# Four-segment cross-attention with output projection, bias and residual

A Trainium2 kernel in raw Bass, and a series of changes to it. Each change is traced through the code, then its result is given.

The kernel walks 32 groups of four batches, with a prologue that loads and splits weights and projects the small segments for all groups at once. TensorE transposes inputs, projects q, k and v, forms scores, multiplies by values and projects the output. ScalarE and VectorE evacuate PSUM, take maxima, exponentials and normalisations, and GPSIMD makes the remaining bf16 parts, merges segments and adds the bias. Queries and keys are split into three bf16 parts in `parts`, stored to DRAM scratch, and reloaded stacked into `q_st` and `k_st`, while the sync engine issues every DMA. Each engine runs its own program, and counting semaphores with values computed from group, batch and part numbers order every reuse of a buffer.

## The inputs

The reference program's inputs, by name, type and shape:

~~~text
x: float32 [128, 128, 320]
ctx_2048: float32 [128, 128, 512]
L0_xattn_to_q_w: float32 [320, 320]
L0_xattn_to_k_w: float32 [512, 320]
L0_xattn_to_v_w: float32 [512, 320]
L0_xattn_to_k_object_w: float32 [512, 320]
L0_xattn_to_v_object_w: float32 [512, 320]
L0_xattn_to_k_others_w: float32 [512, 320]
L0_xattn_to_v_others_w: float32 [512, 320]
L0_xattn_to_k_ip_w: float32 [512, 320]
L0_xattn_to_v_ip_w: float32 [512, 320]
L0_xattn_to_out_w: float32 [320, 320]
L0_xattn_to_out_b: float32 [320]
~~~

## The kernel

This version passes the check below.

~~~python
import concourse.bass as bass
from concourse import mybir
from contextlib import ExitStack
B, S, T = 128, 128, 128
C, CA = 320, 512
H = 20
D = C // H
SEGS = [(0, 77), (77, 81), (81, 85), (85, 128)]
NSEG = len(SEGS)
SCALE = 1.0 / float(D) ** 0.5
P = 128
NB = 4
G = B // NB
QH = 4
NQ = H // QH
NPAIR = NB // 2
SLOTS = 6
Q_PART = [0, 0, 0, 1, 1, 2]
K_PART = [0, 1, 2, 0, 1, 0]
KS = SLOTS * D
HM = H // 2
WS = 24
RM = 2 * NSEG
W = D + 1
CK = CA // P
MKV = 2 * C // P
CT = C - 2 * P
SMALL = [1, 2]
LARGE = [0, 3]
SA, SE = SEGS[SMALL[0]][0], SEGS[SMALL[-1]][1]
NSM = SE - SA
WIDE = {0: (0, SA + SA % 2), 3: (SE - SE % 2, T)}
JOBS = ([("ctx", b) for b in range(NB)] + [("kv", m) for m in range(MKV)] + [("x", b) for b in range(NB)]
        + [("q", m) for m in range(3)] + [("v", b) for b in range(NB)])
JOB_AT = [33, 35, 37, 39] + [1, 3, 5, 7, 8] + [9, 11, 13, 14] + [16, 18, 20] + [22, 24, 26, 28]
EARLY = NB
NJ = len(JOBS)
SMALL_JOBS = len(SMALL) * (NB + MKV)
SPLITS = [("kv", 0), ("kv", 1), ("kv", 2), ("q", 0), ("q", 1), ("q", 2)]
NSP = len(SPLITS)
PR = 3
OT_AT, Y_AT = [2, 3, 3, 3], [3, 4, 4, 4]
MT_AT = 4
MAX_AT = [0, 0, 1, 2, 3]
def job_no(kind, i):
    return JOBS.index((kind, i))
def jobs_at(g, pos, half):
    found = [(g + 2 if n < EARLY else g + 1, n) for n in range(NJ) if JOB_AT[n] == 2 * pos + half]
    return [(gg, n) for gg, n in found if not isinstance(gg, int) or gg < G]
def jobs_before(g, n):
    return SMALL_JOBS + g * NJ + n
def v_seg_pieces():
    pieces = []
    for s, (a, e) in enumerate(SEGS):
        while a < e:
            n = e - a if e - a < 16 else 16 * ((e - a) // 16)
            pieces.append((s, a, n))
            a += n
    return pieces
N_VD = len(v_seg_pieces())
VR = (H - 1) * W + WS + 1
def split_rows(n):
    return CT if SPLITS[n][1] == 2 else P
def xattn_kernel(nc: bass.Bass, x, ctx_in, wq, wk, wv, wko, wvo, wkt, wvt, wki, wvi, wo, bo, shift_rows, out):
    fp32 = mybir.dt.float32
    fp32r = mybir.dt.float32r
    bf16 = mybir.dt.bfloat16
    ALU = mybir.AluOpType
    ACT = mybir.ActivationFunctionType
    AX = mybir.AxisListType
    q_scr = nc.dram_tensor("q_scratch", [G, 3, C, NB * S], bf16, kind="Internal").ap()
    k_scr = nc.dram_tensor("k_scratch", [G, 3, C, NB * T], bf16, kind="Internal").ap()
    small_scr = nc.dram_tensor("small_scratch", [G, P, MKV * NB * NSM], fp32, kind="Internal").ap()
    with ExitStack() as stack:
        def sb(name, shape, dt=fp32):
            return stack.enter_context(nc.sbuf_tensor(name, shape, dt))
        def bank(name):
            return stack.enter_context(nc.psum_tensor(name, [P, 512], fp32))
        def sem(name):
            return stack.enter_context(nc.semaphore(name))
        x_in = sb("x_in", [P, NB, C])
        x_park = sb("x_park", [P, C])
        x_res = sb("x_res", [P, NB, C])
        c_in = sb("c_in", [P, NB, CA])
        aT = [sb(f"aT{i}", [P, CK, NB, S], fp32r) for i in range(2)]
        vT = sb("vT", [P, 3, NB, T])
        w_kv = [sb(f"w_kv{i}", [P, len(LARGE), CK, 2 * C], fp32r) for i in range(2)]
        w_q = [sb(f"w_q{i}", [P, 3, 3 * P], fp32r) for i in range(2)]
        w_o = [sb(f"w_o{i}", [P, 3, C], fp32r) for i in range(2)]
        small = sb("small", [P, MKV, NB, NSM])
        bias = sb("bias", [P, C])
        ident = sb("ident", [P, P])
        zero = sb("zero", [P, 1])
        ident_b = sb("ident_b", [P, P], bf16)
        shift_w = sb("shift_w", [P, HM, T], bf16)
        parts = sb("parts", [P, PR, 3, NB * S], bf16)
        rest = sb("rest", [P, 2, NB * S])
        shift_f = rest[0:HM * RM, :, :].rearrange("p a n -> p (a n)")[:, 0:HM // 2 * T]
        q_all = sb("q_all", [P, NPAIR * H * 2 * S], bf16)
        k_all = sb("k_all", [P, NPAIR * H * 2 * T], bf16)
        q_st, k_st = ([t[:, i * H * 2 * S:(i + 1) * H * 2 * S].rearrange("p (h b n) -> p h b n", h=H, b=2)
                       for i in range(NPAIR)] for t in (q_all, k_all))
        m_seg = sb("m_seg", [P, H, NSEG])
        nm = sb("nm", [P, H, 2, NSEG], bf16)
        mT = sb("mT", [P, 2, 2, S], bf16)
        pT = sb("pT", [P, 2, QH, S])
        v_new = sb("v_new", [P, NPAIR, 2, H, W])
        v_all = sb("v_all", [P, NPAIR * 2 * NSEG * VR])
        v_seg = [v_all[:, i * 2 * NSEG * VR:(i + 1) * 2 * NSEG * VR]
                 .rearrange("p (b a w) -> p b a w", b=2, a=NSEG) for i in range(NPAIR)]
        rl = sb("rl", [P, QH, NSEG, 1])
        o_seg = sb("o_seg", [P, 2, NSEG, H, D])
        o = sb("o", [P, C])
        oT = [sb(f"oT{i}", [P, 3, S], fp32r) for i in range(2)]
        y = sb("y", [P, 2, C])
        w_small = q_all[:, :].bitcast(fp32).rearrange("p (s k c) -> p s k c", s=len(SMALL), k=CK)
        w_large = k_all[:, :].bitcast(fp32).rearrange("p (s k c) -> p s k c", s=len(LARGE), k=CK)
        wq_raw = v_all[:, 0:3 * C].rearrange("p (k c) -> p k c", k=3)
        wo_raw = v_all[:, 3 * C:6 * C].rearrange("p (k c) -> p k c", k=3)
        small_all = v_all[:, 0:G * MKV * NB * NSM].rearrange("p (g m b t) -> p g m b t", g=G, m=MKV, b=NB)
        o_seg_flat = o_seg[:, :, :, :, :].rearrange("p b a h d -> p (b a h d)")
        cT_small = o_seg_flat[:, 0:CK * NB * P].rearrange("p (k t b) -> p k t b", k=CK, t=NB)
        max_ps = [bank(f"max_ps{i}") for i in range(2)]
        sc_ps = [bank(f"sc_ps{i}") for i in range(2)]
        pv_ps = [bank(f"pv_ps{i}") for i in range(2)]
        job_ps = bank("job_ps")
        tail_ps = bank("tail_ps")
        mT_ps = max_ps[1][:, :].bitcast(bf16)
        w_loaded = sem("w_loaded")
        w_small_loaded = sem("w_small_loaded")
        consts_made = sem("consts_made")
        shift_loaded = sem("shift_loaded")
        consts_cast = sem("consts_cast")
        x_loaded = sem("x_loaded")
        c_loaded = sem("c_loaded")
        w_hi_made = sem("w_hi_made")
        w_lo_made = sem("w_lo_made")
        hi_made = sem("hi_made")
        oT_hi_made = sem("oT_hi_made")
        small_stored = sem("small_stored")
        small_loaded = sem("small_loaded")
        pads_made = sem("pads_made")
        v_cleared = sem("v_cleared")
        job_filled = sem("job_filled")
        job_freed = sem("job_freed")
        part1_made = sem("part1_made")
        part2_made = sem("part2_made")
        part3_made = sem("part3_made")
        parts_stored = [sem(f"parts_stored{i}") for i in range(PR)]
        stack_loaded = [sem(f"stack_loaded{i}") for i in range(NPAIR)]
        v_seg_loaded = [sem(f"v_seg_loaded{i}") for i in range(NPAIR)]
        max_filled = sem("max_filled")
        max_reduced = sem("max_reduced")
        nm_hi_made = sem("nm_hi_made")
        nm_made = sem("nm_made")
        mT_filled = sem("mT_filled")
        mT_copied = sem("mT_copied")
        sc_filled = sem("sc_filled")
        exp_done = sem("exp_done")
        pv_filled = sem("pv_filled")
        rl_made = sem("rl_made")
        normalised = sem("normalised")
        o_two_made = sem("o_two_made")
        o_made = sem("o_made")
        oT_filled = sem("oT_filled")
        oT_copied = sem("oT_copied")
        y_filled = sem("y_filled")
        y_made = sem("y_made")
        x_res_made = sem("x_res_made")
        x_parked = sem("x_parked")
        v_head_copied = sem("v_head_copied")
        y_stored = [sem(f"y_stored{i}") for i in range(2)]
        block = stack.enter_context(nc.Block())
        def after(eng, s, value):
            if not isinstance(value, int) or value > 0:
                eng.wait_ge(s, value)
        def groups(eng, body):
            body(0)
            with eng.Fori(1, G - 2) as g:
                body(g)
            body(G - 2)
            body(G - 1)
        def is_last(g):
            return isinstance(g, int) and g == G - 1
        CASTS = 2
        HC = HM // CASTS
        FIRST_JOBS = [(0, n) for n in range(NJ)] + [(1, n) for n in range(EARLY)]
        seg_w = [(wk, wv), (wko, wvo), (wkt, wvt), (wki, wvi)]
        N_W = 2 * len(LARGE) + 2 * 2 + 1
        W_SPLITS = [(w_large, [t[:, :, :, :] for t in w_kv]),
                    (wq_raw[:, 0:2, :], [t[:, 0:2, 0:C] for t in w_q]),
                    (wq_raw[P - CT:P, 2, :], [t[P - CT:P, 2, 0:C] for t in w_q]),
                    (wo_raw[:, 0:2, :], [t[:, 0:2, :] for t in w_o]),
                    (wo_raw[P - CT:P, 2, :], [t[P - CT:P, 2, :] for t in w_o])]
        @block.sync
        def _(sp):
            def load_c(g):
                sp.wait_ge(job_filled, SMALL_JOBS - MKV if isinstance(g, int) and g == 0 else jobs_before(g - 1, NB))
                sp.dma_start(c_in[:, :, :], ctx_in[bass.ts(g, NB)].rearrange("b t c -> t b c")).then_inc(c_loaded, 16)
            def load_small(g):
                if not (isinstance(g, int) and g == 0):
                    sp.wait_ge(job_filled, jobs_before(g - 1, NB + MKV))
                sp.dma_start(small[:, :, :, :].rearrange("p m b t -> p (m b t)"), small_scr[g]).then_inc(small_loaded, 16)
            def load_x(g):
                sp.dma_start(x_in[:, :, :], x[bass.ts(g, NB)].rearrange("b s c -> s b c")).then_inc(x_loaded, 16)
            def store_parts(g, n):
                kind, m = SPLITS[n]
                r = split_rows(n)
                scr = q_scr if kind == "q" else k_scr
                sp.wait_ge(part3_made, g * NSP + n + 1)
                sp.dma_start(scr[g, :, m * P:m * P + r, :].rearrange("a c n -> c a n"),
                             parts[0:r, n % PR, :, :]).then_inc(parts_stored[n % PR], 16)
            def load_stack(g, h, st, scr, part, stored):
                for i in range(PR):
                    sp.wait_ge(parts_stored[i], (g * (NSP // PR) + (stored + PR - 1 - i) // PR) * 16)
                after(sp, sc_filled, (g * NB + 2 * h + 2 - NB) * NQ)
                for i in range(SLOTS):
                    sp.dma_start(st[h][i * D:(i + 1) * D, :, :, :].rearrange("d h b n -> d h (b n)"),
                                 scr[g, part[i], :, h * 2 * S:(h + 1) * 2 * S]
                                 .rearrange("(h d) n -> d h n", d=D)).then_inc(stack_loaded[h], 16)
            def load_k(g, h):
                load_stack(g, h, k_st, k_scr, K_PART, 3)
            def load_q(g, h):
                load_stack(g, h, q_st, q_scr, Q_PART, NSP)
            def load_v_seg(g, h):
                sp.wait_ge(v_cleared, 1)
                sp.wait_ge(job_freed, jobs_before(g, job_no("v", 2 * h + 1) + 1))
                after(sp, pv_filled, (g * NB + 2 * h + 2 - NB) * NQ)
                for s, a, n in v_seg_pieces():
                    sp.dma_start(v_seg[h][a:a + n, :, s, 0:H * W],
                                 v_new[a:a + n, h, :, :, :].rearrange("t b h w -> t b (h w)"))\
                      .then_inc(v_seg_loaded[h], 16)
            def store_y(b, parity):
                sp.wait_ge(y_made, b + 1)
                sp.dma_start(out[b], y[:, parity, :]).then_inc(y_stored[parity], 16)
            def load_small_c(i):
                a, e = SEGS[SMALL[i]]
                after(sp, job_filled, i * (NB + MKV) - MKV)
                sp.dma_start(c_in[:, :, :], ctx_in[:, a:e, :]).then_inc(c_loaded, 16)
            def load_w(w_raw, segs):
                for i, s in enumerate(segs):
                    loaded = w_small_loaded if segs is SMALL else w_loaded
                    for at, w in zip((0, C), seg_w[s]):
                        sp.dma_start(w_raw[:, i, :, at:at + C], w.rearrange("(k p) c -> p k c", p=P)).then_inc(loaded, 16)
            load_small_c(0)
            load_w(w_small, SMALL)
            load_w(w_large, LARGE)
            for w_sb, w in ((wq_raw, wq), (wo_raw, wo)):
                sp.dma_start(w_sb[:, 0:2, :], w[0:2 * P, :].rearrange("(k p) c -> p k c", p=P)).then_inc(w_loaded, 16)
                sp.dma_start(w_sb[P - CT:P, 2, :], w[2 * P:C, :]).then_inc(w_loaded, 16)
            sp.dma_start(bias[:, :], bo.rearrange("(a c) -> a c", a=1).broadcast_to((P, C))).then_inc(w_loaded, 16)
            load_x(0)
            for n in range(CASTS):
                after(sp, consts_cast, n)
                sp.dma_start(shift_f, shift_rows[:, n * HC * T:(n + 1) * HC * T]).then_inc(shift_loaded, 16)
            load_small_c(1)
            load_c(0)
            sp.wait_ge(job_freed, SMALL_JOBS)
            sp.dma_start(small_scr.rearrange("g p n -> p g n"),
                         small_all.rearrange("p g m b t -> p g (m b t)")).then_inc(small_stored, 16)
            sp.wait_ge(small_stored, 16)
            load_small(0)
            for n in range(3):
                store_parts(0, n)
            load_c(1)
            load_k(0, 0)
            for n in range(3, NSP):
                store_parts(0, n)
            load_q(0, 0)
            load_small(1)
            load_v_seg(0, 0)
            def body(g):
                begun = not (isinstance(g, int) and g == 0)
                more = not is_last(g)
                load_k(g, 1)
                load_q(g, 1)
                if more:
                    sp.wait_ge(x_res_made, (g + 1) * NB - 1)
                    sp.wait_ge(x_parked, g + 1)
                    load_x(g + 1)
                load_v_seg(g, 1)
                if not (isinstance(g, int) and g >= G - 2):
                    load_c(g + 2)
                if begun:
                    store_y(g * NB - 2, 0)
                if more:
                    for n in range(2):
                        store_parts(g + 1, n)
                if begun:
                    store_y(g * NB - 1, 1)
                if more:
                    store_parts(g + 1, 2)
                    if not (isinstance(g, int) and g == G - 2):
                        load_small(g + 2)
                if more:
                    for n in range(3, NSP):
                        store_parts(g + 1, n)
                store_y(g * NB, 0)
                if more:
                    load_k(g + 1, 0)
                    load_q(g + 1, 0)
                store_y(g * NB + 1, 1)
                if more:
                    load_v_seg(g + 1, 0)
            body(0)
            with sp.Fori(1, G - 2) as g:
                body(g)
            body(G - 2)
            body(G - 1)
            store_y(B - 2, 0)
            store_y(B - 1, 1)
            for i in range(2):
                sp.wait_ge(y_stored[i], 16 * B // 2)
        @block.gpsimd
        def _(pool):
            pool.memset(ident[:, :], 0.0).then_inc(consts_made, 1)
            pool.memset(ident_b[:, :], 0.0).then_inc(consts_made, 1)
            for t in w_q:
                pool.memset(t[:, :, C:3 * P].bitcast(fp32), 0.0).then_inc(consts_made, 1)
            pool.memset(v_new[:, :, :, :, :], 1.0).then_inc(consts_made, 1)
            pool.memset(zero[:, :], 0.0).then_inc(consts_made, 1)
            pool.memset(mT[:, :, :, :], 0.0).then_inc(consts_made, 1)
            pool.memset(shift_w[:, :, :], 0.0).then_inc(consts_made, 1)
            pool.wait_ge(consts_made, 8)
            for m in (ident, ident_b):
                pool.affine_select(out=m[:, :], in_=m[:, :], compare_op=ALU.not_equal, fill=1.0, base=0,
                                   pattern=[[-1, P]], channel_multiplier=1).then_inc(consts_made, 1)
            def split(g, n):
                r = split_rows(n)
                kind, m = SPLITS[n]
                src, dst = rest[0:r, n % 2, :], parts[0:r, n % PR, :, :]
                pool.wait_ge(job_freed, jobs_before(g, job_no(kind, m) + 1))
                after(pool, parts_stored[n % PR], (g * (NSP // PR) + n // PR) * 16)
                pool.tensor_tensor(dst[:, 1, :], src, zero[0:r, :].broadcast_to((r, NB * S)), ALU.add)\
                    .then_inc(part2_made, 1)
                pool.wait_ge(part2_made, g * NSP + n + 1)
                pool.tensor_tensor(dst[:, 2, :], src, dst[:, 1, :], ALU.subtract).then_inc(part3_made, 1)
            def add_bias(g, s):
                if s < NB - 1:
                    pool.wait_ge(x_loaded, (g + 1) * 16)
                else:
                    pool.wait_ge(x_parked, g + 1)
                after(pool, y_made, g * NB + s + 1 - NB)
                pool.tensor_tensor(x_res[:, s, :], x_in[:, s, :] if s < NB - 1 else x_park[:, :], bias[:, :], ALU.add)\
                    .then_inc(x_res_made, 1)
            def park(g):
                pool.wait_ge(x_loaded, (g + 1) * 16)
                after(pool, x_res_made, g * NB)
                pool.tensor_tensor(x_park[:, :], x_in[:, NB - 1, :], zero[:, :].broadcast_to((P, C)), ALU.add)\
                    .then_inc(x_parked, 1)
            def merge(b, parity):
                pool.wait_ge(normalised, (b + 1) * NQ)
                v = o_seg[:, parity, :, :, :].rearrange("p a h d -> p a (h d)")
                pool.tensor_tensor(v[:, 0:2, :], v[:, 0:2, :], v[:, 2:4, :], ALU.add).then_inc(o_two_made, 1)
                pool.wait_ge(o_two_made, b + 1)
                after(pool, oT_filled, b)
                pool.tensor_tensor(o[:, :], v[:, 0, :], v[:, 1, :], ALU.add).then_inc(o_made, 1)
            pool.wait_ge(job_filled, SMALL_JOBS)
            pool.wait_ge(w_lo_made, len(W_SPLITS))
            for i, t in enumerate((q_all, k_all)):
                pool.memset(t[KS:P, :], 0.0).then_inc(pads_made, 1)
                pool.wait_ge(pads_made, i + 1)
            pool.wait_ge(small_stored, 16)
            pool.memset(v_all[:, :], 0.0).then_inc(v_cleared, 1)
            pool.wait_ge(w_loaded, 16 * N_W)
            for n in range(NSP):
                split(0, n)
            for s in range(2):
                add_bias(0, s)
            def body(g):
                for s in range(NB):
                    b = g * NB + s
                    if s == 0:
                        add_bias(g, 2)
                        park(g)
                    if s == 1:
                        add_bias(g, 3)
                    if s >= 2 and not is_last(g):
                        add_bias(g + 1, s - 2)
                    if s or not (isinstance(g, int) and g == 0):
                        merge(b - 1, (s - 1) % 2)
                    if not is_last(g):
                        for n in range(NSP):
                            if JOB_AT[job_no(*SPLITS[n])] // (2 * NQ) == s:
                                split(g + 1, n)
            groups(pool, body)
            merge(B - 1, 1)
        @block.scalar
        def _(act):
            def evacuate(g, n):
                kind, i = JOBS[n]
                act.wait_ge(job_filled, jobs_before(g, n + 1))
                if kind == "ctx":
                    act.activation(aT[0][:, :, i, :], job_ps[:, :].rearrange("p (k t) -> p k t", k=CK), ACT.Copy)\
                       .then_inc(hi_made, 1)
                elif kind == "x":
                    act.activation(aT[0][:, 0:3, i, :], job_ps[:, 0:3 * S].rearrange("p (k t) -> p k t", k=3), ACT.Copy)\
                       .then_inc(hi_made, 1)
                elif kind == "v":
                    if i % 2 == 0:
                        after(act, v_seg_loaded[i // 2], g * 16 * N_VD)
                    if isinstance(g, int) and g == 0:
                        act.wait_ge(consts_made, 10)
                    act.activation(v_new[:, i // 2, i % 2, :, 0:D], job_ps[:, 0:C].rearrange("p (h d) -> p h d", d=D),
                                   ACT.Copy).then_inc(job_freed, 1)
                elif kind == "kv" and i > 2:
                    act.activation(vT[:, i - 2, :, :], job_ps[:, :].rearrange("p (b t) -> p b t", b=NB), ACT.Copy)\
                       .then_inc(job_freed, 1)
                else:
                    if (kind, i) == ("kv", 2):
                        act.activation(vT[CT:P, 0, :, :], job_ps[CT:P, :].rearrange("p (b t) -> p b t", b=NB), ACT.Copy)\
                           .then_inc(v_head_copied, 1)
                    m = SPLITS.index((kind, i))
                    r = split_rows(m)
                    after(act, parts_stored[m % PR], (g * (NSP // PR) + m // PR) * 16)
                    act.activation(parts[0:r, m % PR, 0, :], job_ps[0:r, :], ACT.Copy).then_inc(part1_made, 1)
            def copy_mT(b, parity):
                act.wait_ge(mT_filled, b + 1)
                after(act, sc_filled, (b - 1) * NQ)
                act.activation(mT[0:HM * RM, parity, :, :], mT_ps[0:HM * RM, 0:2 * S].rearrange("p (a s) -> p a s", a=2),
                               ACT.Copy).then_inc(mT_copied, 1)
            act.wait_ge(consts_made, 10)
            act.wait_ge(w_loaded, 16 * N_W)
            for raw, w_parts in W_SPLITS:
                act.activation(w_parts[0], raw, ACT.Copy).then_inc(w_hi_made, 1)
            for i in range(len(SMALL)):
                for n in range(NB + MKV):
                    act.wait_ge(job_filled, i * (NB + MKV) + n + 1)
                    if n < NB:
                        act.activation(cT_small[:, :, n, :], job_ps[:, :].rearrange("p (k b) -> p k b", k=CK), ACT.Copy)\
                           .then_inc(job_freed, 1)
                    else:
                        act.wait_ge(w_lo_made, len(W_SPLITS))
                        k = SEGS[SMALL[i]][0] - SA
                        act.activation(small_all[:, :, n - NB, :, k:k + NB].rearrange("p g b t -> p t g b"),
                                       job_ps[:, :].rearrange("p (t g b) -> p t g b", t=NB, g=G), ACT.Copy)\
                           .then_inc(job_freed, 1)
            for g, n in FIRST_JOBS:
                evacuate(g, n)
            copy_mT(0, 0)
            def body(g):
                for s in range(NB):
                    b = g * NB + s
                    for j in range(NQ):
                        if j == MT_AT and not (is_last(g) and s == NB - 1):
                            copy_mT(b + 1, (s + 1) % 2)
                        for gg, i in jobs_at(g, s * NQ + j, 0):
                            evacuate(gg, i)
                        n = b * NQ + j
                        act.wait_ge(sc_filled, n + 1)
                        after(act, pv_filled, n - 1)
                        act.activation(pT[:, (s * NQ + j) % 2, :, :],
                                       sc_ps[(s * NQ + j) % 2][:, :].rearrange("p (h s) -> p h s", h=QH),
                                       ACT.Exp, scale=SCALE).then_inc(exp_done, 1)
                        for gg, i in jobs_at(g, s * NQ + j, 1):
                            evacuate(gg, i)
                        if j == OT_AT[s] and (s or not (isinstance(g, int) and g == 0)):
                            copy_oT(b - 1)
            def copy_oT(b):
                act.wait_ge(oT_filled, b + 1)
                after(act, y_filled, b)
                act.activation(oT[0][:, :, :], tail_ps[:, 0:3 * S].rearrange("p (k s) -> p k s", k=3), ACT.Copy)\
                   .then_inc(oT_hi_made, 1)
            groups(act, body)
            copy_oT(B - 1)
        @block.vector
        def _(dve):
            def reduce_max(b, j):
                dve.wait_ge(max_filled, b * NQ + j + 1)
                sc = max_ps[j % 2][:, :].rearrange("p (h t) -> p h t", h=QH)
                hs = slice(j * QH, (j + 1) * QH)
                for s, (a, e) in enumerate(SEGS):
                    last = dve.tensor_reduce(m_seg[:, hs, s:s + 1], sc[:, :, a:e], axis=AX.X, op=ALU.max)
                last.then_inc(max_reduced, 1)
            def negate(b):
                dve.wait_ge(max_reduced, (b + 1) * NQ)
                after(dve, mT_filled, b)
                dve.tensor_scalar(nm[:, :, 0, :], m_seg[:, :, :], -1.0, None, ALU.mult).then_inc(nm_hi_made, 1)
                dve.wait_ge(nm_hi_made, b + 1)
                dve.scalar_tensor_tensor(out=nm[:, :, 1, :], in0=m_seg[:, :, :], scalar=-1.0, in1=nm[:, :, 0, :],
                                         op0=ALU.mult, op1=ALU.subtract).then_inc(nm_made, 1)
            def subtract_part(g, n):
                kind, m = SPLITS[n]
                r = split_rows(n)
                dve.wait_ge(part1_made, g * NSP + n + 1)
                after(dve, part3_made, g * NSP + n - 1)
                dve.tensor_tensor(rest[0:r, n % 2, :], job_ps[0:r, :], parts[0:r, n % PR, 0, :], ALU.subtract)\
                   .then_inc(job_freed, 1)
            def normalise(n, i, s, j):
                dve.wait_ge(pv_filled, n + 1)
                pv = pv_ps[i][:, 0:QH * NSEG * WS].rearrange("p (h a w) -> p h a w", h=QH, a=NSEG)
                after(dve, normalised, n)
                dve.reciprocal(rl[:, :, :, :], pv[:, :, :, D:W]).then_inc(rl_made, 1)
                dve.wait_ge(rl_made, n + 1)
                if j == 0:
                    after(dve, o_made, (n - NQ) // NQ if isinstance(n, int) else merged_before[0])
                dve.tensor_tensor(o_seg[:, s % 2, :, j * QH:(j + 1) * QH, :].rearrange("p a h d -> p h a d"),
                                  pv[:, :, :, 0:D], rl[:, :, :, :].broadcast_to((P, QH, NSEG, D)), ALU.mult)\
                   .then_inc(normalised, 1)
            merged_before = [0]
            def subtract_hi(g, n):
                kind, i = JOBS[n]
                nk = CK if kind == "ctx" else 3
                dve.wait_ge(hi_made, g * 2 * NB + (i if kind == "ctx" else NB + i) + 1)
                dve.tensor_tensor(aT[1][:, 0:nk, i, :], job_ps[:, 0:nk * S].rearrange("p (k t) -> p k t", k=nk),
                                  aT[0][:, 0:nk, i, :].bitcast(fp32), ALU.subtract).then_inc(job_freed, 1)
            def subtract_oT(b):
                dve.wait_ge(oT_hi_made, b + 1)
                dve.tensor_tensor(oT[1][:, :, :], tail_ps[:, 0:3 * S].rearrange("p (k s) -> p k s", k=3),
                                  oT[0][:, :, :].bitcast(fp32), ALU.subtract).then_inc(oT_copied, 1)
            def dve_job(g, n):
                if JOBS[n][0] in ("ctx", "x"):
                    subtract_hi(g, n)
                elif JOBS[n] in SPLITS:
                    subtract_part(g, SPLITS.index(JOBS[n]))
            def add_residual(g, s, b):
                dve.wait_ge(y_filled, b + 1)
                dve.wait_ge(x_res_made, b + 1)
                after(dve, y_stored[s % 2], (g * (NB // 2) + s // 2) * 16)
                dve.tensor_tensor(y[:, s % 2, :], tail_ps[:, 0:C], x_res[:, s, :], ALU.add).then_inc(y_made, 1)
            for n in range(CASTS):
                if n == 0:
                    dve.wait_ge(consts_made, 10)
                dve.wait_ge(shift_loaded, 16 * (n + 1))
                dve.tensor_copy(shift_w[0:HM * RM, HC * n:HC * (n + 1), :], shift_f.rearrange("p (h t) -> p h t", h=HC))\
                   .then_inc(consts_cast, 1)
            for n, (raw, w_parts) in enumerate(W_SPLITS):
                dve.wait_ge(w_hi_made, n + 1)
                dve.tensor_tensor(w_parts[1], raw, w_parts[0].bitcast(fp32), ALU.subtract).then_inc(w_lo_made, 1)
            for g, n in FIRST_JOBS:
                dve_job(g, n)
            for j in range(NQ):
                reduce_max(0, j)
            negate(0)
            def body(g):
                for s in range(NB):
                    b = g * NB + s
                    for j in range(NQ):
                        nxt = not (is_last(g) and s == NB - 1)
                        if nxt:
                            for jj in range(NQ):
                                if MAX_AT[jj] == j:
                                    reduce_max(b + 1, jj)
                            if MAX_AT[NQ - 1] == j:
                                negate(b + 1)
                        for half in range(2):
                            for gg, i in jobs_at(g, s * NQ + j, half):
                                dve_job(gg, i)
                        if s or j or not (isinstance(g, int) and g == 0):
                            q = s * NQ + j - 1
                            merged_before[0] = b - 1
                            ss, jj = divmod(q % (NB * NQ), NQ)
                            normalise(b * NQ + j - 1, q % 2, ss, jj)
                        if j == OT_AT[s] and (s or not (isinstance(g, int) and g == 0)):
                            subtract_oT(b - 1)
                        if j == Y_AT[s] and (s or not (isinstance(g, int) and g == 0)):
                            pg = g if s else g - 1
                            add_residual(pg, (s - 1) % NB, b - 1)
            groups(dve, body)
            normalise(B * NQ - 1, 1, NB - 1, NQ - 1)
            subtract_oT(B - 1)
            add_residual(G - 1, NB - 1, B - 1)
        @block.tensor
        def _(pe):
            PASSES = ((0, 0), (0, 1), (1, 0))
            def passes(dst, pairs):
                last = None
                for i, (w, m) in enumerate(pairs):
                    for a, c in PASSES:
                        last = pe.matmul(dst, w[a], m[c], start=(i == 0 and (a, c) == PASSES[0]),
                                         stop=(i == len(pairs) - 1 and (a, c) == PASSES[-1]))
                return last
            def small_job(i, n):
                after(pe, job_freed, i * (NB + MKV) + n)
                if n < NB:
                    if n == 0:
                        pe.wait_ge(c_loaded, (i + 1) * 16)
                    for k in range(CK):
                        last = pe.transpose(job_ps[:, k * P:(k + 1) * P], c_in[:, n, k * P:(k + 1) * P], ident[:, :])
                else:
                    m = n - NB
                    if i == 0 and m == 0:
                        pe.wait_ge(w_small_loaded, 16 * 2 * len(SMALL))
                    for k in range(CK):
                        last = pe.matmul(job_ps[:, :], w_small[:, i, k, m * P:(m + 1) * P],
                                         cT_small[:, k, :, :].rearrange("p t b -> p (t b)"),
                                         start=(k == 0), stop=(k == CK - 1))
                last.then_inc(job_filled, 1)
            def job(g, n):
                kind, i = JOBS[n]
                pe.wait_ge(job_freed, jobs_before(g, n))
                if kind == "ctx":
                    if i == 0:
                        pe.wait_ge(c_loaded, (len(SMALL) + g + 1) * 16)
                    for k in range(CK):
                        last = pe.transpose(job_ps[:, k * T:(k + 1) * T], c_in[:, i, k * P:(k + 1) * P], ident[:, :])
                elif kind == "x":
                    if i == 0:
                        pe.wait_ge(x_loaded, (g + 1) * 16)
                    for k, at in enumerate((0, P, C - P)):
                        last = pe.transpose(job_ps[:, k * S:(k + 1) * S], x_in[:, i, at:at + P], ident[:, :])
                elif kind == "kv":
                    ps = job_ps[:, :].rearrange("p (b t) -> p b t", b=NB)
                    for l, s in enumerate(LARGE):
                        a, e = WIDE[s]
                        passes(ps[:, :, a:e], [([w[:, l, k, i * P:(i + 1) * P] for w in w_kv],
                                                [t[:, k, :, a:e] for t in aT]) for k in range(CK)])
                    if i == 0:
                        pe.wait_ge(small_loaded, (g + 1) * 16)
                    last = pe.matmul(ps[:, :, SA:SE], ident[:, :], small[:, i, :, :], start=True, stop=True)
                elif kind == "q":
                    last = passes(job_ps[:, :], [([w[f:P, k, i * P:(i + 1) * P] for w in w_q],
                                                  [t[f:P, k, :, :].rearrange("p b s -> p (b s)") for t in aT])
                                                 for k, f in enumerate((0, 0, P - CT))])
                else:
                    for k in range(1, 3):
                        pe.transpose(job_ps[:, CT + (k - 1) * P:CT + k * P], vT[:, k, i, :], ident[:, :])
                    last = pe.transpose(job_ps[:, 0:CT], vT[CT:P, 0, i, :], ident[CT:P, CT:P])
                last.then_inc(job_filled, 1)
            def max_scores(g, s, b, j):
                if j == 0 and s % 2 == 0:
                    pe.wait_ge(stack_loaded[s // 2], (g + 1) * 16 * 2 * SLOTS)
                if j == 1:
                    after(pe, mT_copied, b)
                elif j == 0:
                    after(pe, max_reduced, b * NQ)
                else:
                    pe.wait_ge(max_reduced, b * NQ + j - 1)
                for h in range(QH):
                    hh = j * QH + h
                    last = pe.matmul(max_ps[j % 2][:, h * T:(h + 1) * T], q_st[s // 2][:, hh, s % 2, :],
                                     k_st[s // 2][:, hh, s % 2, :], start=True, stop=True)
                last.then_inc(max_filled, 1)
            def transpose_shifts(b):
                pe.wait_ge(nm_made, b + 1)
                v = nm[:, :, :, :].rearrange("p (a h) r s -> p a (h r s)", a=2)
                for a in range(2):
                    last = pe.transpose(mT_ps[0:HM * RM, a * S:(a + 1) * S], v[:, a, :], ident_b[:, :])
                last.then_inc(mT_filled, 1)
            def scores(s, b, j):
                i = (s * NQ + j) % 2
                if j == 0:
                    pe.wait_ge(mT_copied, b + 1)
                after(pe, exp_done, b * NQ + j - 1)
                for h in range(QH):
                    hh = j * QH + h
                    dst = sc_ps[i][:, h * S:(h + 1) * S]
                    pe.matmul(dst, k_st[s // 2][:, hh, s % 2, :], q_st[s // 2][:, hh, s % 2, :], start=True, stop=False)
                    last = pe.matmul(dst, shift_w[:, hh % HM, :], mT[:, s % 2, hh // HM, :], start=False, stop=True)
                last.then_inc(sc_filled, 1)
            def values(g, s, j, n):
                i = (s * NQ + j) % 2
                pe.wait_ge(exp_done, n + 1)
                if j == 0 and s % 2 == 0:
                    pe.wait_ge(v_seg_loaded[s // 2], (g + 1) * 16 * N_VD)
                after(pe, normalised, n - 1)
                for h in range(QH):
                    hh = j * QH + h
                    last = pe.matmul(pv_ps[i][:, h * NSEG * WS:(h + 1) * NSEG * WS], pT[:, i, h, :],
                                     v_seg[s // 2][:, s % 2, :, hh * W:hh * W + WS], start=True, stop=True)
                last.then_inc(pv_filled, 1)
            def transpose_o(b):
                pe.wait_ge(o_made, b + 1)
                after(pe, y_made, b)
                for k, at in enumerate((0, P, C - P)):
                    last = pe.transpose(tail_ps[:, k * S:(k + 1) * S], o[:, at:at + P], ident[:, :])
                last.then_inc(oT_filled, 1)
            def project(b):
                pe.wait_ge(oT_copied, b + 1)
                last = passes(tail_ps[:, 0:C], [([t[f:P, k, :] for t in oT], [w[f:P, k, :] for w in w_o])
                                                for k, f in enumerate((0, 0, P - CT))])
                last.then_inc(y_filled, 1)
            pe.wait_ge(consts_made, 10)
            for i in range(len(SMALL)):
                for n in range(NB + MKV):
                    small_job(i, n)
            pe.wait_ge(w_lo_made, len(W_SPLITS))
            for g, n in FIRST_JOBS:
                job(g, n)
            pe.wait_ge(pads_made, 2)
            pe.wait_ge(consts_cast, CASTS)
            for j in range(NQ):
                max_scores(0, 0, 0, j)
            transpose_shifts(0)
            def body(g):
                for s in range(NB):
                    b = g * NB + s
                    begun = s or not (isinstance(g, int) and g == 0)
                    for j in range(NQ):
                        if not (is_last(g) and s == NB - 1):
                            for jj in range(NQ):
                                if MAX_AT[jj] == j:
                                    max_scores(g if s < NB - 1 else g + 1, (s + 1) % NB, b + 1, jj)
                        if j == MT_AT and not (is_last(g) and s == NB - 1):
                            transpose_shifts(b + 1)
                        for gg, i in jobs_at(g, s * NQ + j, 0):
                            job(gg, i)
                        scores(s, b, j)
                        for gg, i in jobs_at(g, s * NQ + j, 1):
                            job(gg, i)
                        if j:
                            values(g, s, j - 1, b * NQ + j - 1)
                        elif begun:
                            values(g if s else g - 1, (s - 1) % NB, NQ - 1, b * NQ - 1)
                        if j == OT_AT[s] and begun:
                            transpose_o(b - 1)
                        if j == Y_AT[s] and begun:
                            project(b - 1)
            groups(pe, body)
            values(G - 1, NB - 1, NQ - 1, B * NQ - 1)
            transpose_o(B - 1)
            project(B - 1)
_X = "L0_xattn_"
_INS = ["x", "ctx_2048"] + [_X + n for n in (
    "to_q_w", "to_k_w", "to_v_w", "to_k_object_w", "to_v_object_w", "to_k_others_w", "to_v_others_w",
    "to_k_ip_w", "to_v_ip_w", "to_out_w", "to_out_b")]
def kernel(**inputs):
    import numpy as _np
    import concourse.bacc as _bacc
    from concourse import mybir as _mybir
    from concourse.bass_utils import run_bass_kernel_spmd as _run
    nc = _bacc.Bacc("TRN2", target_bir_lowering=False, num_devices=1)
    arrays, args = {}, []
    for name in _INS:
        a = _np.ascontiguousarray(inputs[name])
        arrays[f"in_{name}"] = a
        args.append(nc.dram_tensor(f"in_{name}", a.shape, _mybir.dt.from_np(a.dtype), kind="ExternalInput").ap())
    rows = _np.zeros((HM, 2, NSEG, HM, T), _np.float32)
    for h in range(HM):
        for s, (a, e) in enumerate(SEGS):
            rows[h, :, s, h, a:e] = 1.0
    arrays["in_shift_rows"] = rows.reshape(HM * RM, HM * T)
    args.append(nc.dram_tensor("in_shift_rows", (HM * RM, HM * T), _mybir.dt.float32, kind="ExternalInput").ap())
    args.append(nc.dram_tensor("out_0", (B, S, C), _mybir.dt.float32, kind="ExternalOutput").ap())
    xattn_kernel(nc, *args)
    r = _run(nc, [arrays], core_ids=[0])
    return r.results[0]["out_0"]
~~~

## The check

Each version is built for the chip and then run in the instruction-level simulator with its race detector on. The run must end, and the outputs must be finite and agree with the reference within bounds. A version can fail by a data race (a PSUM bank conflict among them), a semaphore race, a deadlock, NaN or inf, wrong values, a read of memory that it has not written, or a refusal by the build. The simulator fills memory that was never written with NaN and refuses most reads of bytes that still belong to an earlier tile.

## Change 1, to the kernel above

~~~diff
--- before.py
+++ after.py
@@ -290,13 +290,14 @@
                     store_y(g * NB - 1, 1)
                 if more:
                     store_parts(g + 1, 2)
+                    sp.wait_ge(x_res_made, (g + 1) * NB)
+                    load_x(g + 1)
                     if not (isinstance(g, int) and g == G - 2):
                         load_small(g + 2)
+                store_y(g * NB, 0)
                 if more:
                     for n in range(3, NSP):
                         store_parts(g + 1, n)
-                store_y(g * NB, 0)
-                if more:
                     load_k(g + 1, 0)
                     load_q(g + 1, 0)
                 store_y(g * NB + 1, 1)
@@ -328,9 +329,12 @@
             def split(g, n):
                 r = split_rows(n)
                 kind, m = SPLITS[n]
-                src, dst = rest[0:r, n % 2, :], parts[0:r, n % PR, :, :]
+                src, dst = rest[0:r, n % 2, :], parts[0:r, n % 2, :, :]
                 pool.wait_ge(job_freed, jobs_before(g, job_no(kind, m) + 1))
-                after(pool, parts_stored[n % PR], (g * (NSP // PR) + n // PR) * 16)
+                if n >= 2:
+                    pool.wait_ge(parts_stored[n % 2], g * (NSP // 2) * 16 + 16 * (n // 2))
+                else:
+                    after(pool, parts_stored[n % 2], g * (NSP // 2) * 16)
                 pool.tensor_tensor(dst[:, 1, :], src, zero[0:r, :].broadcast_to((r, NB * S)), ALU.add)\
                     .then_inc(part2_made, 1)
                 pool.wait_ge(part2_made, g * NSP + n + 1)
~~~

The change adds a `load_x(g + 1)` behind a wait on `x_res_made`, moves `store_y(g * NB, 0)` ahead of three stores, and makes `split` use slot `n % 2` of `parts` and `parts_stored`. Two things are to be checked: whether `split`, `evacuate`, `subtract_part` and `store_parts` agree on each part's slot and count, and whether `x_loaded` and the loads of `x_in` match their readers.

For part 2, `evacuate` writes `parts[0:r, m % PR, 0, :]` and `subtract_part` reads `parts[0:r, n % PR, 0, :]`. With `PR = 3` both use slot 2. `split(0, 2)` now writes planes 1 and 2 of `parts[0:r, n % 2, :, :]`, which is slot 0. Its wait asks for `parts_stored[0]` at 16, which `store_parts(0, 0)` supplies, so it runs and raises `part3_made` to 3.

`store_parts(0, 2)` waits for that 3 and reads `parts[0:r, n % PR, :, :]`, all three planes of slot 2. `evacuate` wrote plane 0; no instruction has written planes 1 and 2. Parts 0 and 1 agree because n % 2 equals n % 3 there. The prologue's third store reads unwritten memory.

`load_x(g + 1)` is now issued twice in each body but the last, so `x_loaded` gains 32 a group while its readers wait for `(g + 1) * 16`. The second load also rewrites `x_in` without waiting for group g + 1's readers. This second fault starts in `body(0)`, issued after the prologue's stores, so the unwritten planes are met first.

Verdict: it reads memory that it has not written, or goes out of bounds.

Result: the version read memory that it had not written, or went out of bounds.

~~~text
RuntimeError: Attempt to read data for sbuf tensor parts (id: 25) accessed memory that's partially uninitialized
~~~

## Change 2, to the kernel above

~~~diff
--- before.py
+++ after.py
@@ -115,8 +115,9 @@
         y = sb("y", [P, 2, C])
         w_small = q_all[:, :].bitcast(fp32).rearrange("p (s k c) -> p s k c", s=len(SMALL), k=CK)
         w_large = k_all[:, :].bitcast(fp32).rearrange("p (s k c) -> p s k c", s=len(LARGE), k=CK)
-        wq_raw = v_all[:, 0:3 * C].rearrange("p (k c) -> p k c", k=3)
-        wo_raw = v_all[:, 3 * C:6 * C].rearrange("p (k c) -> p k c", k=3)
+        parts_flat = parts[:, :, :, :].rearrange("p r a n -> p (r a n)").bitcast(fp32)
+        wq_raw = parts_flat[:, 0:3 * C].rearrange("p (k c) -> p k c", k=3)
+        wo_raw = parts_flat[:, 3 * C:6 * C].rearrange("p (k c) -> p k c", k=3)
         small_all = v_all[:, 0:G * MKV * NB * NSM].rearrange("p (g m b t) -> p g m b t", g=G, m=MKV, b=NB)
         o_seg_flat = o_seg[:, :, :, :, :].rearrange("p b a h d -> p (b a h d)")
         cT_small = o_seg_flat[:, 0:CK * NB * P].rearrange("p (k t b) -> p k t b", k=CK, t=NB)
@@ -147,6 +148,7 @@
         part2_made = sem("part2_made")
         part3_made = sem("part3_made")
         parts_stored = [sem(f"parts_stored{i}") for i in range(PR)]
+        q_tail_loaded = sem("q_tail_loaded")
         stack_loaded = [sem(f"stack_loaded{i}") for i in range(NPAIR)]
         v_seg_loaded = [sem(f"v_seg_loaded{i}") for i in range(NPAIR)]
         max_filled = sem("max_filled")
~~~

The change places `wq_raw` and `wo_raw` in an fp32 view of `parts` instead of in `v_all`, and declares a semaphore `q_tail_loaded`. Two things are to be checked: whether the view `parts_flat` holds all `6 * C` columns with the layout that the loads and casts use, and whether the last reads of `wq_raw` and `wo_raw` precede the first writes of `parts` by `evacuate` and `split`.

`parts` holds 3 × 3 × 512 bf16 elements per partition, 9216 bytes, so `parts_flat` has 2304 fp32 columns. `wq_raw` takes columns 0 to 959 and `wo_raw` 960 to 1919, each viewed as three rows of 320. The loads fill `w_sb[:, 0:2, :]` and `w_sb[P - CT:P, 2, :]`, and `W_SPLITS` reads exactly those pieces. The unloaded lower 64 partitions of row 2 have no reader, and 1920 columns fit in 2304.

The raw weights are read by ScalarE's casts, which raise `w_hi_made`, and by VectorE's subtractions, each behind `dve.wait_ge(w_hi_made, n + 1)`. A `w_lo_made` of 5 therefore means that all five casts and all five subtractions are complete. ScalarE meets `act.wait_ge(w_lo_made, len(W_SPLITS))` in its small jobs, before the first `evacuate`. GPSIMD meets `pool.wait_ge(w_lo_made, len(W_SPLITS))` before its first `split`. Both writers of `parts` thus follow the last raw read, and `store_parts` waits on `part3_made`, after all three planes are rewritten. `q_tail_loaded` is neither raised nor awaited.

Verdict: it passes the check.

Result: the version passed the check.

## Change 3, to the kernel above

~~~diff
--- before.py
+++ after.py
@@ -383,6 +383,10 @@
                         for n in range(NSP):
                             if JOB_AT[job_no(*SPLITS[n])] // (2 * NQ) == s:
                                 split(g + 1, n)
+                    if s == 2:
+                        merge(b - 1, (s - 1) % 2)
+                    if s >= 2 and not is_last(g):
+                        add_bias(g + 1, s - 2)
             groups(pool, body)
             merge(B - 1, 1)
         @block.scalar
~~~

The change adds, after the splits in the GPSIMD loop body, a call of `merge` at `s == 2` and calls of `add_bias` for the next group at `s >= 2`, keeping the earlier calls. Two things are to be checked: whether each batch's `o_seg` is summed once, with `o_made` advancing as its waiters count, and whether `x_res_made` advances once per batch as its waiters assume.

In group 0 at `s == 2`, b is 2 and the kept call runs `merge(1, 1)`. Its first add folds segments 2 and 3 into 0 and 1 and raises `o_two_made` to 2. After `split(1, 5)` the added call runs `merge(1, 1)` again. `normalised` has already reached 10, so its first add rewrites `o_seg`, folding segments 2 and 3 in twice.

The next line, `pool.wait_ge(o_two_made, b + 1)`, asks for 2, which the earlier call left behind; `oT_filled` needs only 1, also met. The second add then reads `o_seg` with no wait on the add still writing it. The Trainium skill, in "GPSIMD Engine Reference", says that completion does not hold back the next Pool instruction. This is a race on `o_seg`, and the doubled sum is wrong on a chip too.

`x_res_made` stands at 2 after the prologue and reaches 8 after `body(0)`, where six batches have been prepared. Batch 6 waits for 7, which no longer implies that `add_bias(1, 2)` has run. That second fault starts behind the repeated `merge` in GPSIMD's program, so the race comes first.

Verdict: it fails with a data race.

Result: the version failed with a data race.

~~~text
RaceCondition: Single-core race (core 0)
READ(o_seg) without proper synchronization with prior op WRITE(o_seg) which is Pool instruction #53, but this READ is only synchronized with Pool instructions through #51.
Prior Instruction I-654 :  PL TensorTensor wait:S[normalised]>=10 out=[dt.float32@o_seg_set+1280:[[2560, 128], [1, 640]]] in=[dt.float32@o_seg_set+1280:[[2560, 128], [1, 640]], dt.float32@o_seg_set+1920:[[2560, 128], [1, 640]]] op=AluOpType.add  update:S[o_two_made]++1
Current Instruction I-657 :  PL TensorTensor wait:S[oT_filled]>=1 out=[dt.float32@o_set:[[320, 128], [1, 320]]] in=[dt.float32@o_seg_set+1280:[[2560, 128], [1, 320]], dt.float32@o_seg_set+1600:[[2560, 128], [1, 320]]] op=AluOpType.add  update:S[o_made]++1
~~~

## Change 4, to the kernel above

~~~diff
--- before.py
+++ after.py
@@ -147,6 +147,7 @@
         part2_made = sem("part2_made")
         part3_made = sem("part3_made")
         parts_stored = [sem(f"parts_stored{i}") for i in range(PR)]
+        q_tail_loaded = sem("q_tail_loaded")
         stack_loaded = [sem(f"stack_loaded{i}") for i in range(NPAIR)]
         v_seg_loaded = [sem(f"v_seg_loaded{i}") for i in range(NPAIR)]
         max_filled = sem("max_filled")
@@ -182,6 +183,7 @@
             body(G - 1)
         def is_last(g):
             return isinstance(g, int) and g == G - 1
+        HQ = 2 * P // D
         CASTS = 2
         HC = HM // CASTS
         FIRST_JOBS = [(0, n) for n in range(NJ)] + [(1, n) for n in range(EARLY)]
@@ -210,18 +212,22 @@
                 sp.wait_ge(part3_made, g * NSP + n + 1)
                 sp.dma_start(scr[g, :, m * P:m * P + r, :].rearrange("a c n -> c a n"),
                              parts[0:r, n % PR, :, :]).then_inc(parts_stored[n % PR], 16)
-            def load_stack(g, h, st, scr, part, stored):
+            def load_stack(g, h, st, scr, part, stored, h0, h1, loaded):
                 for i in range(PR):
                     sp.wait_ge(parts_stored[i], (g * (NSP // PR) + (stored + PR - 1 - i) // PR) * 16)
                 after(sp, sc_filled, (g * NB + 2 * h + 2 - NB) * NQ)
                 for i in range(SLOTS):
-                    sp.dma_start(st[h][i * D:(i + 1) * D, :, :, :].rearrange("d h b n -> d h (b n)"),
-                                 scr[g, part[i], :, h * 2 * S:(h + 1) * 2 * S]
-                                 .rearrange("(h d) n -> d h n", d=D)).then_inc(stack_loaded[h], 16)
+                    sp.dma_start(st[h][i * D:(i + 1) * D, h0:h1, :, :].rearrange("d h b n -> d h (b n)"),
+                                 scr[g, part[i], h0 * D:h1 * D, h * 2 * S:(h + 1) * 2 * S]
+                                 .rearrange("(h d) n -> d h n", d=D)).then_inc(loaded, 16)
             def load_k(g, h):
-                load_stack(g, h, k_st, k_scr, K_PART, 3)
+                load_stack(g, h, k_st, k_scr, K_PART, 3, 0, H, stack_loaded[h])
             def load_q(g, h):
-                load_stack(g, h, q_st, q_scr, Q_PART, NSP)
+                load_stack(g, h, q_st, q_scr, Q_PART, NSP, 0, H, stack_loaded[h])
+            def load_q_head(g):
+                load_stack(g, 0, q_st, q_scr, Q_PART, NSP - 1, 0, HQ, stack_loaded[0])
+            def load_q_tail(g):
+                load_stack(g, 0, q_st, q_scr, Q_PART, NSP, HQ, H, q_tail_loaded)
             def load_v_seg(g, h):
                 sp.wait_ge(v_cleared, 1)
                 sp.wait_ge(job_freed, jobs_before(g, job_no("v", 2 * h + 1) + 1))
@@ -266,7 +272,8 @@
             load_k(0, 0)
             for n in range(3, NSP):
                 store_parts(0, n)
-            load_q(0, 0)
+            load_q_head(0)
+            load_q_tail(0)
             load_small(1)
             load_v_seg(0, 0)
             def body(g):
@@ -375,14 +382,16 @@
                         park(g)
                     if s == 1:
                         add_bias(g, 3)
-                    if s >= 2 and not is_last(g):
-                        add_bias(g + 1, s - 2)
-                    if s or not (isinstance(g, int) and g == 0):
+                    if s != 2 and (s or not (isinstance(g, int) and g == 0)):
                         merge(b - 1, (s - 1) % 2)
                     if not is_last(g):
                         for n in range(NSP):
                             if JOB_AT[job_no(*SPLITS[n])] // (2 * NQ) == s:
                                 split(g + 1, n)
+                    if s == 2:
+                        merge(b - 1, (s - 1) % 2)
+                    if s >= 2 and not is_last(g):
+                        add_bias(g + 1, s - 2)
             groups(pool, body)
             merge(B - 1, 1)
         @block.scalar
@@ -620,6 +629,8 @@
             def max_scores(g, s, b, j):
                 if j == 0 and s % 2 == 0:
                     pe.wait_ge(stack_loaded[s // 2], (g + 1) * 16 * 2 * SLOTS)
+                if j == HQ // QH and s == 0:
+                    pe.wait_ge(q_tail_loaded, (g + 1) * 16 * SLOTS)
                 if j == 1:
                     after(pe, mT_copied, b)
                 elif j == 0:
~~~

The change splits the prologue's load of `q_st[0]` into `load_q_head` and `load_q_tail`, adds a wait on `q_tail_loaded` in `max_scores`, and moves `add_bias` and the `s == 2` `merge` after the splits. Two things are to be checked: whether the reordered GPSIMD calls leave no cycle of waits, and whether `q_tail_loaded` and `stack_loaded[0]` reach the values awaited in every group.

At `s == 2` GPSIMD now runs `split(g + 1, 5)`, then `merge`, then `add_bias(g + 1, 0)`. The split needs q job 2, which TensorE issues at position 10 of the group. The merge's `o_made` is first awaited by `transpose_o` at position 13, and this `add_bias` serves the next group's residual. Nothing up to position 10 waits for a call moved in that group, so the reordering makes no circle.

`stack_loaded[0]` gains 96 from `load_k` and 96 from `load_q_head(0)` or the body's `load_q(g + 1, 0)`: 192 a group, as awaited. `q_tail_loaded` is raised only by the prologue's `load_q_tail(0)`, six DMAs, so it stays at 96. `HQ // QH` is 4, and group 0 asks for 96.

In `body(0)` at s = 3, j = 3, TensorE calls `max_scores(1, 0, 4, 4)` and waits for 192. No remaining instruction adds to that semaphore. TensorE stops before that position's `scores`, ScalarE then starves on `sc_filled`, VectorE on `max_filled`, and the sync engine's `load_k(1, 1)` on `sc_filled` at 20. The kernel deadlocks.

Verdict: it deadlocks.

Result: the version deadlocked.

~~~text
DeadlockException: Deadlock detected!
simulate(): machine quiescent with 10 timeline(s) still parked — deadlock:
  The program has branches, so an instruction said to be still to come may never run.
  Core 0: PE is stuck at I-3882 (EventSemaphore, just before kernel.py:642): q_tail_loaded (Sem123) is 96 and must be >= 192. Everything found on this core that adds to it has run; SP I-118 (DMACopy, kernel.py:220) is the last in program order.
  Core 0: ACT is stuck at I-1133 (EventSemaphore, just before kernel.py:461): sc_filled (Sem134) is 18 and must be >= 19. PE I-3895 (Matmult, kernel.py:660) would add 1, but comes 12 instructions after I-3882, where PE is stuck; 61 more instructions would add to it.
[cut]
~~~

## Change 5, to the kernel above

~~~diff
--- before.py
+++ after.py
@@ -242,6 +242,9 @@
                     loaded = w_small_loaded if segs is SMALL else w_loaded
                     for at, w in zip((0, C), seg_w[s]):
                         sp.dma_start(w_raw[:, i, :, at:at + C], w.rearrange("(k p) c -> p k c", p=P)).then_inc(loaded, 16)
+            def load_shifts(n):
+                after(sp, consts_cast, n)
+                sp.dma_start(shift_f, shift_rows[:, n * HC * T:(n + 1) * HC * T]).then_inc(shift_loaded, 16)
             load_small_c(0)
             load_w(w_small, SMALL)
             load_w(w_large, LARGE)
@@ -250,11 +253,10 @@
                 sp.dma_start(w_sb[P - CT:P, 2, :], w[2 * P:C, :]).then_inc(w_loaded, 16)
             sp.dma_start(bias[:, :], bo.rearrange("(a c) -> a c", a=1).broadcast_to((P, C))).then_inc(w_loaded, 16)
             load_x(0)
-            for n in range(CASTS):
-                after(sp, consts_cast, n)
-                sp.dma_start(shift_f, shift_rows[:, n * HC * T:(n + 1) * HC * T]).then_inc(shift_loaded, 16)
+            load_shifts(0)
             load_small_c(1)
             load_c(0)
+            load_shifts(1)
             sp.wait_ge(job_freed, SMALL_JOBS)
             sp.dma_start(small_scr.rearrange("g p n -> p g n"),
                          small_all.rearrange("p g m b t -> p g (m b t)")).then_inc(small_stored, 16)
~~~

The change puts the `shift_rows` loads into a function `load_shifts` and issues the second one after `load_small_c(1)` and `load_c(0)`. Two things are to be checked: whether `shift_f`, which lies in `rest`, is free of other live data from the second load until its cast, and whether the waits in `load_small_c(1)` and `load_c(0)` can be met before `shift_loaded` reaches its second value.

`shift_f` is 640 columns of `rest` on 80 partitions. The second load waits for `consts_cast` at 1, so the first cast has read the old rows. The other writer of `rest` is `subtract_part`, which VectorE issues behind both casts in its FIFO queue. The buffer is free for the second load.

`load_small_c(1)` waits for `job_filled` at 4, which the first four transpose jobs supply. `load_c(0)` waits for `SMALL_JOBS - MKV`, which is 13, and `load_shifts(1)` is issued after it. TensorE fills jobs 0 to 3, ScalarE frees them, and TensorE fills job 4, so `job_filled` is 5. Its next job waits for `job_freed` at 5.

ScalarE's turn at job 4 includes `act.wait_ge(w_lo_made, len(W_SPLITS))`, which needs 5. VectorE raises `w_lo_made` only after both casts, and the second cast waits for `shift_loaded` at 32 while it holds 16. The load that would add the other 16 is behind the sync engine's wait for 13. Sync waits on TensorE, TensorE on ScalarE, ScalarE on VectorE, and VectorE on sync: a deadlock.

Verdict: it deadlocks.

Result: the version deadlocked.

~~~text
DeadlockException: Deadlock detected!
simulate(): machine quiescent with 53 timeline(s) still parked — deadlock:
  core 0 I-1624: parked on SemWait { wait: SyncWait { sync_type: semaphore, id: 103, ant_name: Some("shift_loaded"), wait_mode: sem_ge_imm, wait_value: Some(32), wait_reg: None }, receive_overhead_ns: 7 }
  core 0 I-1626: parked on DeviceAcquire { device: Engine { engine: DVE, component: WAIT_STAGE }, role: OTHER, parts: DeviceParts { mask: 65535, mode: 0 } }
  core 0 I-1628: parked on DeviceAcquire { device: Engine { engine: DVE, component: WAIT_STAGE }, role: OTHER, parts: DeviceParts { mask: 65535, mode: 0 } }
  core 0 I-1630: parked on DeviceAcquire { device: Engine { engine: DVE, component: WAIT_STAGE }, role: OTHER, parts: DeviceParts { mask: 65535, mode: 0 } }
[cut]
~~~

## Change 6, to the kernel above

~~~diff
--- before.py
+++ after.py
@@ -147,6 +147,7 @@
         part2_made = sem("part2_made")
         part3_made = sem("part3_made")
         parts_stored = [sem(f"parts_stored{i}") for i in range(PR)]
+        q_tail_loaded = sem("q_tail_loaded")
         stack_loaded = [sem(f"stack_loaded{i}") for i in range(NPAIR)]
         v_seg_loaded = [sem(f"v_seg_loaded{i}") for i in range(NPAIR)]
         max_filled = sem("max_filled")
@@ -182,6 +183,7 @@
             body(G - 1)
         def is_last(g):
             return isinstance(g, int) and g == G - 1
+        HQ = 2 * P // D
         CASTS = 2
         HC = HM // CASTS
         FIRST_JOBS = [(0, n) for n in range(NJ)] + [(1, n) for n in range(EARLY)]
@@ -210,18 +212,22 @@
                 sp.wait_ge(part3_made, g * NSP + n + 1)
                 sp.dma_start(scr[g, :, m * P:m * P + r, :].rearrange("a c n -> c a n"),
                              parts[0:r, n % PR, :, :]).then_inc(parts_stored[n % PR], 16)
-            def load_stack(g, h, st, scr, part, stored):
+            def load_stack(g, h, st, scr, part, stored, h0, h1, loaded):
                 for i in range(PR):
                     sp.wait_ge(parts_stored[i], (g * (NSP // PR) + (stored + PR - 1 - i) // PR) * 16)
                 after(sp, sc_filled, (g * NB + 2 * h + 2 - NB) * NQ)
                 for i in range(SLOTS):
-                    sp.dma_start(st[h][i * D:(i + 1) * D, :, :, :].rearrange("d h b n -> d h (b n)"),
-                                 scr[g, part[i], :, h * 2 * S:(h + 1) * 2 * S]
-                                 .rearrange("(h d) n -> d h n", d=D)).then_inc(stack_loaded[h], 16)
+                    sp.dma_start(st[h][i * D:(i + 1) * D, h0:h1, :, :].rearrange("d h b n -> d h (b n)"),
+                                 scr[g, part[i], h0 * D:h1 * D, h * 2 * S:(h + 1) * 2 * S]
+                                 .rearrange("(h d) n -> d h n", d=D)).then_inc(loaded, 16)
             def load_k(g, h):
-                load_stack(g, h, k_st, k_scr, K_PART, 3)
+                load_stack(g, h, k_st, k_scr, K_PART, 3, 0, H, stack_loaded[h])
             def load_q(g, h):
-                load_stack(g, h, q_st, q_scr, Q_PART, NSP)
+                load_stack(g, h, q_st, q_scr, Q_PART, NSP, 0, H, stack_loaded[h])
+            def load_q_head(g):
+                load_stack(g, 0, q_st, q_scr, Q_PART, NSP - 1, 0, HQ, stack_loaded[0])
+            def load_q_tail(g):
+                load_stack(g, 0, q_st, q_scr, Q_PART, NSP, HQ, H, q_tail_loaded)
             def load_v_seg(g, h):
                 sp.wait_ge(v_cleared, 1)
                 sp.wait_ge(job_freed, jobs_before(g, job_no("v", 2 * h + 1) + 1))
@@ -266,7 +272,8 @@
             load_k(0, 0)
             for n in range(3, NSP):
                 store_parts(0, n)
-            load_q(0, 0)
+            load_q_head(0)
+            load_q_tail(0)
             load_small(1)
             load_v_seg(0, 0)
             def body(g):
@@ -292,13 +299,14 @@
                     store_parts(g + 1, 2)
                     if not (isinstance(g, int) and g == G - 2):
                         load_small(g + 2)
-                if more:
-                    for n in range(3, NSP):
-                        store_parts(g + 1, n)
+                    store_parts(g + 1, 3)
                 store_y(g * NB, 0)
                 if more:
+                    store_parts(g + 1, 4)
                     load_k(g + 1, 0)
-                    load_q(g + 1, 0)
+                    load_q_head(g + 1)
+                    store_parts(g + 1, 5)
+                    load_q_tail(g + 1)
                 store_y(g * NB + 1, 1)
                 if more:
                     load_v_seg(g + 1, 0)
@@ -375,14 +383,16 @@
                         park(g)
                     if s == 1:
                         add_bias(g, 3)
-                    if s >= 2 and not is_last(g):
-                        add_bias(g + 1, s - 2)
-                    if s or not (isinstance(g, int) and g == 0):
+                    if s != 2 and (s or not (isinstance(g, int) and g == 0)):
                         merge(b - 1, (s - 1) % 2)
                     if not is_last(g):
                         for n in range(NSP):
                             if JOB_AT[job_no(*SPLITS[n])] // (2 * NQ) == s:
                                 split(g + 1, n)
+                    if s == 2:
+                        merge(b - 1, (s - 1) % 2)
+                    if s >= 2 and not is_last(g):
+                        add_bias(g + 1, s - 2)
             groups(pool, body)
             merge(B - 1, 1)
         @block.scalar
@@ -620,6 +630,8 @@
             def max_scores(g, s, b, j):
                 if j == 0 and s % 2 == 0:
                     pe.wait_ge(stack_loaded[s // 2], (g + 1) * 16 * 2 * SLOTS)
+                if j == HQ // QH and s == 0:
+                    pe.wait_ge(q_tail_loaded, (g + 1) * 16 * SLOTS)
                 if j == 1:
                     after(pe, mT_copied, b)
                 elif j == 0:
~~~

The change loads `q_st[0]` in every group through `load_q_head` and `load_q_tail`, interleaves these with the part stores, and moves `add_bias` and the `s == 2` `merge` after the splits. Two things are to be checked: whether the waits on `parts_stored`, `stack_loaded[0]` and `q_tail_loaded` cover the heads each reader uses, and whether the new sync and GPSIMD orders leave no cycle of waits.

`HQ` is 16, so `load_q_head` carries heads 0 to 15, rows 0 to 255, from parts 3 and 4, and `load_q_tail` carries heads 16 to 19 from part 5. Passing `NSP - 1` awaits 2, 2 and 1 stores of the group on the three `parts_stored` semaphores; `NSP` awaits 2, 2 and 2. Each load follows its own rows' stores. Per group `stack_loaded[0]` gains 96 + 96 and `q_tail_loaded` gains 96, matching the awaited 192 and 96 per group. The tail wait sits at j = 4, the quad of heads 16 to 19, and that batch's `scores` come later in TensorE's program.

`load_q_head(g + 1)` needs `sc_filled` through position 9 of group g, and `store_y(g * NB, 0)` a residual made at position 9. `store_parts(g + 1, 5)` needs `split(g + 1, 5)`, fed by q job 2 at position 10. That split now precedes `merge`, whose `o_made` is first awaited at position 13, and `add_bias`, which serves the next group. TensorE awaits the tail at position 18. Each of these waits points to earlier work, so there is no cycle.

Verdict: it passes the check.

Result: the version passed the check.

## Change 7, on top of change 6

~~~diff
--- before.py
+++ after.py
@@ -272,8 +272,7 @@
             load_k(0, 0)
             for n in range(3, NSP):
                 store_parts(0, n)
-            load_q_head(0)
-            load_q_tail(0)
+            load_q(0, 0)
             load_small(1)
             load_v_seg(0, 0)
             def body(g):
~~~

The change replaces the prologue's `load_q_head(0)` and `load_q_tail(0)` with one `load_q(0, 0)`, leaving the calls in the loop body as they are. Two things are to be checked: whether `stack_loaded[0]` still reaches the count that `max_scores` awaits in each group, and whether `q_tail_loaded` reaches the count that `max_scores` awaits in each group.

`load_q(0, 0)` issues six DMAs over heads 0 to 19 and raises `stack_loaded[0]` by 96. With the 96 of `load_k(0, 0)` that makes 192, the value `max_scores` awaits for group 0. Later groups add 96 from `load_k` and 96 from `load_q_head`, so this count holds.

`q_tail_loaded` is raised only inside `load_q_tail`, whose one remaining call is `load_q_tail(g + 1)` in the sync body. TensorE's prologue runs `max_scores(0, 0, 0, j)`, and at j = `HQ // QH` = 4 it waits for 96 while the semaphore holds 0.

The first tail load, in `body(0)`, is behind `store_parts(1, 0)`, which waits for `part3_made` at 7. That needs GPSIMD's `split(1, 0)`, which waits for `job_freed` at 18 + 20 + 5 = 43. TensorE has issued the 18 small jobs and the 24 of `FIRST_JOBS`, so `job_freed` ends at 42. Job 43 lies in TensorE's body, behind the stuck wait. TensorE waits on sync, sync on GPSIMD, and GPSIMD on TensorE. `transpose_shifts(0)` never runs either, which leaves ScalarE in `copy_mT`: a deadlock.

Verdict: it deadlocks.

Result: the version deadlocked.

~~~text
DeadlockException: Deadlock detected!
simulate(): machine quiescent with 19 timeline(s) still parked — deadlock:
  core 0 I-1050: parked on SemWait { wait: SyncWait { sync_type: semaphore, id: 132, ant_name: Some("mT_filled"), wait_mode: sem_ge_imm, wait_value: Some(1), wait_reg: None }, receive_overhead_ns: 8 }
  core 0 I-1052: parked on DeviceAcquire { device: Engine { engine: Activation, component: WAIT_STAGE }, role: OTHER, parts: DeviceParts { mask: 65535, mode: 0 } }
  core 0 I-1054: parked on DeviceAcquire { device: Engine { engine: Activation, component: WAIT_STAGE }, role: OTHER, parts: DeviceParts { mask: 65535, mode: 0 } }
  core 0 I-152: parked on SemWait { wait: SyncWait { sync_type: semaphore, id: 119, ant_name: Some("part3_made"), wait_mode: sem_ge_imm, wait_value: Some(7), wait_reg: None }, receive_overhead_ns: 0 }
[cut]
~~~

## Change 8, on top of change 6

~~~diff
--- before.py
+++ after.py
@@ -383,7 +383,9 @@
                         park(g)
                     if s == 1:
                         add_bias(g, 3)
-                    if s != 2 and (s or not (isinstance(g, int) and g == 0)):
+                    if s >= 2 and not is_last(g):
+                        add_bias(g + 1, s - 2)
+                    if s or not (isinstance(g, int) and g == 0):
                         merge(b - 1, (s - 1) % 2)
                     if not is_last(g):
                         for n in range(NSP):
~~~

The change calls `add_bias` for the next group and `merge` ahead of the splits, including at `s == 2`, and keeps the calls that follow the splits. Two things are to be checked: whether `x_res_made` advances once for each batch as `add_residual` and `load_x` count it, and whether each batch's `o_seg` is summed once, with `o_two_made` and `o_made` matching their waits.

`x_res_made` is 2 after the prologue, and `add_bias(0, 2)` and `add_bias(0, 3)` bring it to 4. At s = 2 and s = 3 `add_bias(1, s - 2)` now runs both before and after the splits, so `body(0)` ends at 8 with six batches prepared. `add_residual` for batch 6 waits for 7, which no longer implies that `add_bias(1, 2)` has run. This count is wrong, and its effect starts in group 1.

In group 0 at `s == 2` the widened condition runs `merge(1, 1)`, leaving `o_two_made` at 2. After `split(1, 5)` the retained `if s == 2:` runs `merge(1, 1)` again. `normalised` has already reached 10, so its first add writes `o_seg` afresh, adding segments 2 and 3 a second time.

Its `pool.wait_ge(o_two_made, b + 1)` asks for 2, met by the earlier call, and `oT_filled` at 1 is met too. The second add reads `o_seg` without waiting for that write; per the Trainium skill's "GPSIMD Engine Reference", completion of one Pool instruction does not hold back the next. The race on `o_seg` arises in group 0, ahead of the residual fault.

Verdict: it fails with a data race.

Result: the version failed with a data race.

~~~text
RaceCondition: Single-core race (core 0)
READ(o_seg) without proper synchronization with prior op WRITE(o_seg) which is Pool instruction #53, but this READ is only synchronized with Pool instructions through #51.
Prior Instruction I-701 :  PL TensorTensor wait:S[normalised]>=10 out=[dt.float32@o_seg_set+1280:[[2560, 128], [1, 640]]] in=[dt.float32@o_seg_set+1280:[[2560, 128], [1, 640]], dt.float32@o_seg_set+1920:[[2560, 128], [1, 640]]] op=AluOpType.add  update:S[o_two_made]++1
Current Instruction I-704 :  PL TensorTensor wait:S[oT_filled]>=1 out=[dt.float32@o_set:[[320, 128], [1, 320]]] in=[dt.float32@o_seg_set+1280:[[2560, 128], [1, 320]], dt.float32@o_seg_set+1600:[[2560, 128], [1, 320]]] op=AluOpType.add  update:S[o_made]++1
~~~
